# A change to a kernel

A Trainium2 kernel in raw Bass. Each change is traced through the code before it is run; then its result is given, and at the end why.

## The inputs

From the reference program:

~~~python
kernel_name = 'mk_xattn_seq_d1_seqx_r4_4a12cb'
~~~

The reference program's inputs, by name, type and shape:

~~~text
x: float32 [4, 512, 320]
ctx_2048: float32 [4, 512, 512]
fside_Bx4x4_0: float32 [4, 4, 4]
L0_xattn_w_q: float32 [320, 320]
L0_xattn_w_k: float32 [512, 320]
L0_xattn_w_v: float32 [512, 320]
L0_xattn_w_k_ip: float32 [512, 320]
L0_xattn_w_v_ip: float32 [512, 320]
L0_xattn_w_out: float32 [320, 320]
L0_xattn_b_out: float32 [320]
~~~

## The kernel

This version passes the check below. Parts that the changes do not touch are left out, as marked.

~~~python
import concourse.bass as bass
from concourse import mybir
from contextlib import ExitStack
def cross_attention_kernel(
    nc: bass.Bass,
    x: bass.AP,
    x_t: bass.AP,
    ctx_t: bass.AP,
    ctx_ip_t: bass.AP,
    bbox: bass.AP,
    w_q: bass.AP,
    w_k: bass.AP,
# ... lines 13 to 16 left out
    b_out: bass.AP,
    grid: bass.AP,
    eye: bass.AP,
# ... lines 20 to 26 stand in the diff
    B, S, D = x.shape
    C = ctx_t.shape[1]
    H, DH, NIP = 20, D // 20, 8
    T = ctx_t.shape[2] - NIP
    NEG = -10000.0
    GH = 4
    NG = H // GH
    NT = 4
    QT, KT = S // NT, T // NT
    HT = 128 // DH
# ... lines 37 to 55 stand in the diff
    PIECES = {"q": ND, "k": NC, "qk": NC, "v": NC, "f": ND, "vip": NC}
    NEXT = ("q", "k", "qk", "v")
    LAST = ("pt", "oip", "f")
    BEFORE_MX = [("q", 0), ("k", 0), ("q", 1), ("k", 1), ("qk", 2), ("kip", 0)]
    PROLOGUE = BEFORE_MX + [("v", i) for i in range(NT - 1)] + [("mt", 0), ("v", NT - 1)]
    WARM_UP = 4
    EPILOGUE = [("pt", 0), ("pt", 1)] + [("oip", i) for i in range(ND)]
    PROJ = [("q", 0), ("k", 0), ("q", 1), ("k", 1), ("qk", 2)]
    NP = len(PROJ)
    def plan(has_last, has_next):
        def kept(task):
            if task[0] in NEXT or task in (("mt", 0), ("ips", 0)):
                return has_next
            return has_last or task[0] not in LAST
# ... lines 70 to 80 stand in the diff
        return {at + c: (task, c) for at, task in plan(has_last, has_next).items()
                for c in range(PIECES.get(task[0], 1))}
    def by_end(has_last, has_next):
        return {at + PIECES.get(task[0], 1) - 1: task for at, task in plan(has_last, has_next).items()}
    def batch_of(task, b):
        if task[0] in NEXT or task in (("mt", 0), ("ips", 0)):
            return b + 1
        return b - 1 if task[0] in LAST else b
    class Turns:
# ... lines 90 to 94 left out
        def bank(self, task):
            return (self.place[task] + self.odd) % 2
        def uses(self, task):
            return self.half + (self.place[task] + self.odd) // 2
# ... lines 99 to 109 left out
    PRO = Turns(PROLOGUE, 0, 0)
# ... lines 111 to 114 left out
    with ctx:
        def sb(name, shape, dt=fp32):
            return ctx.enter_context(nc.sbuf_tensor(name, shape, dt))
        def pb(name):
            return ctx.enter_context(nc.psum_tensor(name, [128, 512], fp32))
        def sem(name):
            return ctx.enter_context(nc.semaphore(name))
        wq = sb("wq", [128, ND, D])
        wk = sb("wk", [128, NC, D])
        wv = sb("wv", [128, NC, D])
# ... lines 125 to 144 stand in the diff
        den = sb("den", [128, ND, S])
        denc = sb("denc", [128, 2, GH * S // 128])
        oT = sb("oT", [128, ND, S])
        xres = sb("xres", [128, NT, D])
        ob = sb("ob", [128, NT, D])
# ... lines 150 to 158 stand in the diff
        ips = sb("ips", [128, NT, H * NIP])
        ipp = sb("ipp", [128, NT, H * NIP])
        ipmax = sb("ipmax", [128, NT * H])
        ipden = sb("ipden", [128, NT * H])
        pT = sb("pT", [128, 2, S])
        boxes = sb("boxes", [128, B, 4, 4])
        gxy = sb("gxy", [128, NT, 2])
# ... lines 166 to 173 stand in the diff
        st_bank = [pb(f"st_bank{i}") for i in range(2)]
        mx_bank = [pb(f"mx_bank{i}") for i in range(2)]
        pv_bank = [pb(f"pv_bank{i}") for i in range(2)]
        work = [pb(f"work{i}") for i in range(2)]
        wide_bank = st_bank + mx_bank
        tail_bank = mx_bank + st_bank
        x_in, c_in, xres_in = sem("x_in"), sem("c_in"), sem("xres_in")
# ... lines 181 to 192 stand in the diff
        mx_done, mx_read = sem("mx_done"), sem("mx_read")
        m_step, m_parts = sem("m_step"), sem("m_parts")
        m_rows = sem("m_rows")
        st_done, exp_done, pv_done = sem("st_done"), sem("exp_done"), sem("pv_done")
        og_made, og_out = sem("og_made"), sem("og_out")
        placed = [sem(f"placed{t}") for t in range(ND)]
        den_in = [sem("den_in_even"), sem("den_in_odd")]
        den_inv, den_out, normed = sem("den_inv"), sem("den_out"), sem("normed")
        kip_first, kip_step, kip_parts, kip_out, kip_in = (sem("kip_first"), sem("kip_step"),
# ... lines 202 to 209 left out
        picked, tail_inverted, tail_normed, tail_made, tail_f, tail_ob = (
            sem("picked"), sem("tail_inverted"), sem("tail_normed"), sem("tail_made"),
            sem("tail_f"), sem("tail_ob"))
# ... lines 213 to 215 left out
        def _(sp):
            def ready(v):
                if not isinstance(v, int):
# ... lines 219 to 237 stand in the diff
                tile, r = (2 * t + kind, 0) if rows == 128 else (NP - 1, kind * rows)
                stack, width = (qst, S) if kind == 0 else (kst, T)
                stored_parts = ready(16 * (b + 1))
                if units_done is not None:
                    units_done = ready(units_done)
# ... lines 243 to 263 stand in the diff
                sp.dma_start(og_d[g].rearrange("j c d s -> (j c d) s"), og[:, g % 2]).then_inc(og_out, 16)
            def place_output(b, g, tn=None):
                n = NG * b + g
                t, r = g // 2, (g % 2) * GH * DH
                read = ("oip", t)
                over = g % 2 == 0 and tn is not None and tn.has(read)
                stored_group, uses = ready(16 * (n + 1)), ready(tn.uses(read) + 1) if over else None
# ... lines 271 to 275 left out
            def spread_den(b, g):
# ... lines 277 to 281 left out
                sp.dma_start(den[r:r + GH * DH, t, :],
                             den_d[g].unsqueeze(1).broadcast_to([GH, DH, S])).then_inc(placed[t], 16)
            def load_residual(b):
                if not (isinstance(b, int) and b == 0):
                    sp.wait_ge(stored, 16 * NT * b)
                sp.dma_start(xres[:, :, :], x[b].rearrange("(n p) d -> p n d", p=QT)).then_inc(xres_in, 16)
            def store_output(b, i, tn):
                sp.wait_ge(work_free[tn.bank(("f", i))], tn.uses(("f", i)) + 1)
# ... lines 290 to 302 stand in the diff
            def lay_blocks(heads):
                sp.wait_ge(vip_out, 16)
                sp.wait_ge(zeroed_p, 3)
# ... lines 306 to 309 left out
            def iteration(b, has_last, has_next):
# ... lines 311 to 317 left out
                if not has_next:
                    spread_den(b - 1, NG - 2)
                if has_last:
# ... lines 321 to 337 stand in the diff
                    store_ip_values(tn)
# ... lines 339 to 343 left out
                if has_next:
# ... lines 345 to 357 left out
                            store_output(b - 1, i, tn)
# ... lines 359 to 365 stand in the diff
                        lay_blocks(range(16, 20))
# ... lines 367 to 376 left out
            sp.dma_start(wq[0:TILES[-1][1], ND - 1, :], w_q[256:D]).then_inc(wq_in, 16)
            load_x(0)
# ... lines 379 to 392 stand in the diff
            fill_stacks(2, 0, None)
            stack_ip_keys()
            for t, rows in TILES:
# ... lines 396 to 402 stand in the diff
                sp.wait_ge(tail_ob, i + 1)
# ... lines 404 to 410 stand in the diff
                other = [t for t in tasks if tn.bank(t) != tn.bank(which)]
                if other:
                    last = max(other, key=lambda t: tn.place[t])
                    pe.wait_ge(work_free[tn.bank(last)], tn.uses(last) + 1)
            def piece(which, c, b, tn):
                kind, i = which
                bank = work[tn.bank(which)]
                uses = tn.uses(which)
# ... lines 419 to 421 left out
                if kind == "q":
                    if i == 0 and c == 0:
                        pe.wait_ge(x_in, 16 * ND * (b + 1))
                    last = nc.tensor.matmul(bank[:, :], wq[:, c, 128 * i:128 * (i + 1)],
                                            xT[:, c, :], start=(c == 0), stop=ends)
                elif kind == "k":
                    if i == 0 and c == 0:
                        pe.wait_ge(c_in, 16 * (b + 1))
                    last = nc.tensor.matmul(bank[:, :], wk[:, c, 128 * i:128 * (i + 1)],
                                            cT[:, c, :], start=(c == 0), stop=ends)
                elif kind == "qk":
# ... lines 433 to 435 left out
                    last = nc.tensor.matmul(bank[64:128, :], wk[:, c, 128 * i:D], cT[:, c, :],
                                            start=(c == 0), stop=ends)
                elif kind == "v":
                    last = nc.tensor.matmul(bank[0:KT, 0:D], cT[:, c, i * KT:(i + 1) * KT], wv[:, c, :],
# ... lines 440 to 455 stand in the diff
                    cols = min(128, H * NIP - 128 * i)
                    for n in range(NT):
                        last = nc.tensor.transpose(bank[0:cols, n * QT:(n + 1) * QT],
                                                   ipp[:, n, 128 * i:128 * i + cols], idf[:, :])
                elif kind == "oip":
# ... lines 461 to 463 left out
                    last = nc.tensor.matmul(bank[0:TILES[i][1], :], vb[:, i, 0:TILES[i][1]], pT[:, i // 2, :],
                                            start=True, stop=True)
                elif kind == "f":
# ... lines 467 to 469 left out
                    last = nc.tensor.matmul(bank[:, 0:D], oT[:, c, i * QT:(i + 1) * QT], wo[:, c, :],
                                            start=(c == 0), stop=ends)
                elif kind in ("den", "num"):
                    pe.wait_ge(og_made, NG * b + i + 1)
                    pe.wait_ge(pick_made, 1)
                    last = nc.tensor.matmul(bank[64:64 + GH * DH, :], pick[:, 1 if kind == "den" else 0, :],
                                            og[:, i % 2, :], start=True, stop=True)
                elif kind == "kip":
                    pe.wait_ge(cip_in, 16)
                    pe.wait_ge(wip_in, 16)
                    for t, rows in TILES:
                        for cc in range(NC):
                            last = nc.tensor.matmul(bank[0:rows, t * B * NIP:(t + 1) * B * NIP],
                                                    wip[:, cc, 128 * t:128 * t + rows], cipT[:, cc, :],
                                                    start=(cc == 0), stop=(cc == NC - 1))
                elif kind == "vip":
                    if c == 0:
                        pe.wait_ge(wip_in, 32)
                    last = nc.tensor.matmul(bank[0:B * NIP, 0:D], cipT[:, c, :], wip[:, c, :],
                                            start=(c == 0), stop=ends)
                if ends:
                    last.then_inc(work_done, 1)
            def task(which, b, tn):
                for c in range(PIECES.get(which[0], 1)):
                    piece(which, c, b, tn)
            def st(b, s, j, wide, first_wide):
                g, kt = s // NT, s % NT
# ... lines 497 to 503 stand in the diff
                    pe.wait_ge(exp_done, i - 3)
# ... lines 505 to 521 stand in the diff
                if kt == 0:
                    pe.wait_ge(values_made, NG * b + g + 1)
# ... lines 524 to 526 left out
                pe.wait_ge(exp_done, UNITS * b + (s + 1) * SLOTS)
                for j in range(GH):
                    last = nc.tensor.matmul(pv_bank[g % 2][32 * j:32 * (j + 1), :], vaug[:, kt, g * GH + j, :],
                                            P[:, s % 2, j, :], start=(kt == 0), stop=(kt == NT - 1))
                last.then_inc(pv_done, 1)
            def iteration(b, has_last, has_next):
                tn = turns(b, has_last, has_next)
                pieces = by_piece(has_last, has_next)
                for s in range(STEPS):
                    wide = not has_next and s >= WIDE
# ... lines 537 to 553 stand in the diff
                                pv(b - 1, STEPS - 1)
# ... lines 555 to 557 left out
            pe.wait_ge(zeroed_v, 1)
# ... lines 559 to 574 left out
            for u in range(NT, LEAD):
                for j in range(SLOTS):
                    mx(0, u, j)
# ... lines 578 to 584 stand in the diff
            pe.wait_ge(og_made, NG * B)
# ... lines 586 to 604 left out
        def _(act):
            def copy_out(dst, src, which, tn):
                nc.scalar.activation(dst, src, ACT.Copy).then_inc(work_free[tn.bank(which)], 1)
            def task(which, b, tn):
# ... lines 609 to 613 left out
                if which in PROJ:
# ... lines 615 to 621 stand in the diff
                    copy_out(vst[:, i, :], bank[0:KT, 0:D], which, tn)
# ... lines 623 to 630 stand in the diff
                    nc.scalar.activation(ips[:, :, i * GH * NIP:(i + 1) * GH * NIP],
                                         bank[:, 0:NT * GH * NIP].rearrange("p (n c) -> p n c", n=NT),
                                         ACT.Copy, scale=SCALE).then_inc(work_free[tn.bank(which)], 1)
                elif kind == "pt":
                    cols = min(128, H * NIP - 128 * i)
# ... lines 636 to 642 stand in the diff
            def exp(b, s, j, wide):
                i = UNITS * b + s * SLOTS + j
# ... lines 645 to 681 left out
            act.dma_start(gxy[:, :, :], grid.rearrange("(n p) c -> p n c", p=QT)).then_inc(box_in, 16)
# ... lines 683 to 685 left out
            for which in PROLOGUE:
                task(which, 0, PRO)
# ... lines 688 to 694 stand in the diff
        def _(dve):
            def task(which, b, tn):
# ... lines 697 to 699 left out
                bank = work[tn.bank(which)]
# ... lines 701 to 718 stand in the diff
                    dve.wait_ge(normed, ND * b + i + 1)
                    nc.vector.tensor_tensor(oT[0:rows, i, :], bank[0:rows, :], num[0:rows, i, :],
                                            ALU.add).then_inc(free, 1)
# ... lines 722 to 733 left out
                elif kind == "num":
                    dve.wait_ge(work_done, tn.done(which))
                    before = ("den", i)
                    dve.wait_ge(work_free[tn.bank(before)], tn.uses(before) + 1)
                    nc.vector.tensor_tensor(num[64:128, i // 2, :], bank[64:128, :], tail_inv[64:128, :],
                                            ALU.mult).then_inc(free, 1)
                elif kind == "kip":
# ... lines 741 to 777 stand in the diff
                    for i in (NT - 2, NT - 1):
                        dve.wait_ge(work_free[tn.bank(("v", i))], tn.uses(("v", i)) + 1)
                if isinstance(b, int) and b == 0:
                    dve.wait_ge(zeroed_p, 4)
                else:
                    dve.wait_ge(pv_done, STEPS * (b - 1) + NT * (g + 1))
# ... lines 784 to 831 left out
                            nc.vector.reciprocal(ipden[:, :], ipden[:, :]).then_inc(ip_inv, 1)
# ... lines 833 to 838 stand in the diff
                    nc.vector.tensor_tensor(
# ... lines 840 to 843 left out
            nc.vector.tensor_tensor(compared[:, 0], compared[:, 0], compared[:, 1], ALU.mult).then_inc(box_step, 1)
# ... lines 845 to 851 left out
            nc.vector.tensor_scalar(mask_rows[:, :, 4:8], inside, 1.0, -NEG, ALU.subtract, ALU.mult).then_inc(mask_made, 1)
            dve.wait_ge(box_step, 4 * B + 4)
            nc.vector.tensor_scalar(mask_rows[:, :, 0:4], anyin[:, :].unsqueeze(2).broadcast_to([128, B * NT, 4]),
                                    NEG, None, ALU.mult).then_inc(mask_made, 1)
# ... lines 856 to 862 stand in the diff
                for j in range(SLOTS):
                    row_max(0, u, j)
            cut_maxima(0, 0)
            for u in range(NT, LEAD):
                for j in range(SLOTS):
                    row_max(0, u, j)
# ... lines 869 to 875 stand in the diff
                q = slice(i * QT, (i + 1) * QT)
                nc.vector.reciprocal(tail_inv[0:rows, q], pv_bank[1][0:rows, q]).then_inc(tail_inverted, 1)
# ... lines 878 to 883 left out
                nc.vector.tensor_tensor(oT[0:rows, ND - 1, q], work[EPI.bank(("oip", ND - 1))][0:rows, q],
                                        tail_num[0:rows, q], ALU.add).then_inc(tail_made, 1)
# ... lines 886 to 888 left out
            rows = GH * DH
# ... lines 890 to 908 left out
            tail_output(2)
# ... lines 910 to 922 stand in the diff
                nc.gpsimd.tensor_tensor(out=num[0:rows, t], in0=num[0:rows, t], in1=den[0:rows, t],
                                        op=ALU.mult).then_inc(normed, 1)
            def add_bias(b):
                pool.wait_ge(xres_in, 16 * (b + 1))
                nc.gpsimd.tensor_tensor(out=xres[:, :, :], in0=xres[:, :, :],
                                        in1=bias[:, :].unsqueeze(1).broadcast_to([128, NT, D]),
                                        op=ALU.add).then_inc(res_made, 1)
            heads = ipp[:, :, :].rearrange("p n (h k) -> p (n h) k", k=NIP)
            def mask_scores(b, tn):
# ... lines 932 to 934 left out
                for n in range(NT):
                    last = nc.gpsimd.tensor_tensor(
# ... lines 937 to 948 left out
            def lay_ip_values(b, tn):
                if isinstance(b, int) and b == 0:
                    pool.wait_ge(vblocks_in, 16 * H)
                if tn.has(("oip", 2)):
                    pool.wait_ge(work_done, tn.done(("oip", 2)))
                nc.gpsimd.tensor_copy(vb[:, :, :], vblocks[:, b, :, :]).then_inc(vb_made, 1)
# ... lines 955 to 970 stand in the diff
                else:
# ... lines 972 to 979 left out
                else:
                    pool.wait_ge(placed[1], 64 * (b + 1) - 32)
# ... lines 982 to 1001 stand in the diff
        'L0_xattn_w_k_ip', 'L0_xattn_w_v_ip', 'L0_xattn_w_out', 'L0_xattn_b_out']
# ... lines 1003 to 1011 left out
        args.append(nc.dram_tensor(name, a.shape, _mybir.dt.from_np(a.dtype), kind="ExternalInput").ap())
# ... lines 1013 to 1021 left out
    width = next(w for w in range(int(seq ** 0.5), seq + 1) if seq % w == 0)
# ... lines 1023 to 1035 left out
~~~

## The check

Each version is built for the chip and then run in the instruction-level simulator with its race detector on. The run must end, and the outputs must be finite and agree with the reference within bounds. A version can fail by a data race, a semaphore race, a deadlock, NaN or inf, wrong values, a read of memory that it has not written, or a refusal by the build. The simulator fills memory that was never written with NaN and refuses most reads of bytes that still belong to an earlier tile. The race detector takes semaphore waits and drains, with what follows from them, as order. Queue order serves between TensorE's matmuls and transposes, except in the row-tile case below; on another engine it does not order a compute instruction's write after an earlier compute instruction's read, whatever the distance. It also counts as data races, when nothing orders them, two engines on one PSUM bank and 32-partition quadrant, reads included; two matmuls from different row tiles of one tiling mode into one bank and quadrant; and two Pool instructions in which different Q7 cores both read or both write the same 16 partitions, the cores being counted from each operand's start partition. A wait on an engine's compute instruction covers its earlier compute instructions. Most reads of SBUF or PSUM bytes last written under another tensor's name are refused, padding included.

## Change 1, to the kernel above

~~~diff
--- before.py
+++ after.py
@@ -20,7 +20,7 @@
     out: bass.AP,
 ):
     fp32 = mybir.dt.float32
-    bf16 = mybir.dt.bfloat16
+    f32r = mybir.dt.float32r
     ALU = mybir.AluOpType
     ACT = mybir.ActivationFunctionType
     AX = mybir.AxisListType
@@ -37,19 +37,22 @@
     NC = C // 128
     TILES = [(t, min(128, D - 128 * t)) for t in range((D + 127) // 128)]
     ND = len(TILES)
-    PAIRS = [(0, 0), (1, 0), (2, 0), (0, 1), (1, 1), (0, 2), (1, 2)]
+    PARTS = 2
+    PAIRS = [(0, 0), (0, 1), (1, 0)]
     SR = DH * len(PAIRS)
+    HALF = 64
+    FILLS = 2 * 2 * len(PAIRS)
     STEPS, SLOTS = NG * NT, GH
     UNITS = STEPS * SLOTS
     LEAD = 6
     WIDE = STEPS - LEAD + 1
     SCALE = float(DH) ** -0.5
     PLAN = {
-        1: ("q", 0), 4: ("k", 0), 8: ("pt", 0), 10: ("mt", 1), 11: ("ips", 1), 12: ("pt", 1),
-        13: ("q", 1), 16: ("k", 1), 21: ("oip", 0), 22: ("qk", 2), 26: ("mt", 2), 27: ("ips", 2),
-        29: ("oip", 1), 34: ("oip", 2), 36: ("f", 0), 39: ("f", 1), 42: ("mt", 3), 43: ("ips", 3),
-        44: ("v", 0), 48: ("v", 1), 52: ("v", 2), 58: ("mt", 4), 59: ("ips", 4), 60: ("v", 3),
-        66: ("f", 2), 70: ("f", 3), 74: ("mt", 0), 75: ("ips", 0),
+        1: ("q", 0), 4: ("k", 0), 8: ("pt", 0), 9: ("ips", 1), 10: ("mt", 1), 12: ("pt", 1),
+        13: ("q", 1), 16: ("k", 1), 20: ("ips", 2), 21: ("oip", 0), 22: ("qk", 2), 26: ("mt", 2),
+        29: ("oip", 1), 34: ("oip", 2), 35: ("ips", 3), 36: ("f", 0), 39: ("f", 1), 42: ("mt", 3),
+        44: ("v", 0), 48: ("v", 1), 52: ("v", 2), 57: ("ips", 4), 58: ("mt", 4), 60: ("v", 3),
+        66: ("f", 2), 70: ("f", 3), 73: ("ips", 0), 74: ("mt", 0),
     }
     FIRST = {21: ("ips_first", 0), 36: ("vip", 0)}
     ENDING = {69: ("den", NG - 2), 70: ("num", NG - 2)}
@@ -70,11 +73,12 @@
         kept_tasks = {at: task for at, task in PLAN.items() if kept(task)}
         if not has_last:
             kept_tasks.update(FIRST)
-            kept_tasks[29] = kept_tasks.pop(11)
+            kept_tasks[29] = kept_tasks.pop(9)
+            kept_tasks[33] = kept_tasks.pop(20)
         if not has_next:
             kept_tasks[44] = kept_tasks.pop(66)
             kept_tasks[48] = kept_tasks.pop(70)
-            kept_tasks[52] = kept_tasks.pop(59)
+            kept_tasks[52] = kept_tasks.pop(57)
             kept_tasks.update(ENDING)
         return kept_tasks
     def by_piece(has_last, has_next):
@@ -125,20 +129,17 @@
         wo = sb("wo", [128, ND, D])
         bias = sb("bias", [128, D])
         idf = sb("idf", [128, 128])
-        idb = sb("idb", [128, 128], bf16)
         pick = sb("pick", [128, 2, GH * DH])
         xT = sb("xT", [128, ND, S])
         cT = sb("cT", [128, NC, T + NIP])
-        parts = sb("parts", [128, NP, 3, S], bf16)
-        resid = sb("resid", [128, 2, S])
-        qst = sb("qst", [128, H, S], bf16)
-        kst = sb("kst", [128, H, T], bf16)
+        parts = sb("parts", [128, NP, PARTS, S])
+        qst = sb("qst", [128, H // 2, S])
+        kst = sb("kst", [128, H // 2, T])
         vst = sb("vst", [KT, NT, D])
         vaug = sb("vaug", [KT, NT, H, 2 * DH])
-        mrow = sb("mrow", [128, GH * NT])
-        mres = sb("mres", [128, GH * NT])
-        mparts = sb("mparts", [128, 3 * GH * NT], bf16)
-        mT = sb("mT", [3 * GH * NT, 128], bf16)
+        mrow = sb("mrow", [128, 2, GH * NT])
+        mparts = sb("mparts", [128, 2, PARTS, GH // 2 * NT])
+        mT = sb("mT", [PARTS * GH * NT, 128])
         P = sb("P", [KT, 2, GH, S])
         og = sb("og", [128, 2, S])
         num = sb("num", [128, ND, S])
@@ -150,9 +151,9 @@
         tail_inv = sb("tail_inv", [128, S])
         tail_num = sb("tail_num", [128, S])
         cipT = sb("cipT", [128, NC, B * NIP])
-        kipr = sb("kipr", [128, ND, B * NIP])
-        kipp = sb("kipp", [128, 3, ND, B * NIP], bf16)
-        kipst = sb("kipst", [SR, H, B * NIP], bf16)
+        kipp = sb("kipp", [128, PARTS, ND, B * NIP])
+        kipst = sb("kipst", [128, H // 2, B, 2 * NIP])
+        spare = sb("spare", [1, 1])
         vips = sb("vips", [B * NIP, D])
         vblocks = sb("vblocks", [128, B, ND, 128])
         vb = sb("vb", [128, ND, 128])
@@ -166,8 +167,8 @@
         compared = sb("compared", [128, 4, B * NT * 4])
         anyin = sb("anyin", [128, B * NT])
         mask = sb("mask", [128, B, NT, NIP])
-        parts_d = nc.dram_tensor("parts_scratch", [NP, 3, 128, S], bf16, kind="Internal").ap()
-        kip_d = nc.dram_tensor("kip_scratch", [3, D, B * NIP], bf16, kind="Internal").ap()
+        parts_d = nc.dram_tensor("parts_scratch", [NP, PARTS, 128, S], fp32, kind="Internal").ap()
+        kip_d = nc.dram_tensor("kip_scratch", [PARTS, D, B * NIP], fp32, kind="Internal").ap()
         vip_d = nc.dram_tensor("vip_scratch", [B * NIP, D], fp32, kind="Internal").ap()
         den_d = nc.dram_tensor("den_scratch", [NG, GH, S], fp32, kind="Internal").ap()
         og_d = nc.dram_tensor("og_scratch", [NG, GH, 2, DH, S], fp32, kind="Internal").ap()
@@ -181,12 +182,10 @@
         wq_in, wk_in, wv_in, wo_in = sem("wq_in"), sem("wk_in"), sem("wv_in"), sem("wo_in")
         wip_in, eye_in, box_in, cip_in, bias_in = (sem("wip_in"), sem("eye_in"), sem("box_in"),
                                                    sem("cip_in"), sem("bias_in"))
-        zeroed_v, zeroed_p, idb_made = sem("zeroed_v"), sem("zeroed_p"), sem("idb_made")
+        zeroed_v, zeroed_p = sem("zeroed_v"), sem("zeroed_p")
         work_done = sem("work_done")
         work_free = [sem(f"work_free{i}") for i in range(2)]
         first_part = sem("first_part")
-        parts_made = sem("parts_made")
-        second_part = sem("second_part")
         parts_out = [sem(f"parts_out{i}") for i in range(NP)]
         stacked = [sem(f"stacked{t}") for t in range(ND)]
         values_made = sem("values_made")
@@ -219,19 +218,17 @@
                     sp.lower_val(v)
                 return v
             def after_next(b):
-                if isinstance(b, int):
-                    return b + 2
-                return (b + 2 - b // (B - 2)).with_bounds(min_val=3, max_val=B - 1)
+                return b + 2
             def load_x(b):
                 for t, rows in TILES:
                     sp.dma_start(xT[0:rows, t, :], x_t[b, 128 * t:128 * t + rows]).then_inc(x_in, 16)
             def load_ctx(b):
                 sp.dma_start(cT[:, :, :], ctx_t[b].rearrange("(c p) n -> p c n", p=128)).then_inc(c_in, 16)
-            def store_parts(i, b):
-                cut, read = ready(NP * b + i + 1), ready(16 * 2 * len(PAIRS) * b)
-                sp.wait_ge(parts_made, cut)
-                if not (isinstance(b, int) and b == 0):
-                    sp.wait_ge(stacked[i // 2], read)
+            def store_parts(i, b, tn):
+                which = PROJ[i]
+                sp.wait_ge(work_free[tn.bank(which)], tn.uses(which) + 1)
+                if b > 0:
+                    sp.wait_ge(stacked[i // 2], 16 * FILLS * b)
                 sp.dma_start(parts_d[i].rearrange("i r s -> r i s"), parts[:, i]).then_inc(parts_out[i], 16)
             def fill_stack(kind, t, b, units_done):
                 rows = TILES[t][1]
@@ -243,21 +240,29 @@
                 sp.wait_ge(parts_out[tile], stored_parts)
                 if units_done is None:
                     sp.wait_ge(zeroed_p, 2)
+                    sp.wait_ge(zeroed_v, 7)
                 else:
                     sp.wait_ge(st_done, units_done)
+                pairs_of_heads = slice(t * HT // 2, (t * HT + rows // DH) // 2)
                 for slot, pair in enumerate(PAIRS):
-                    sp.dma_start(
-                        stack[slot * DH:(slot + 1) * DH, t * HT:t * HT + rows // DH, :],
-                        parts_d[tile, pair[kind], r:r + rows, 0:width].rearrange("(h d) s -> d h s", d=DH),
-                    ).then_inc(stacked[t], 16)
+                    for odd in range(2):
+                        at = odd * HALF + slot * DH
+                        sp.dma_start(
+                            stack[at:at + DH, pairs_of_heads, :],
+                            parts_d[tile, pair[kind], r:r + rows, 0:width].rearrange(
+                                "(h two d) s -> two d h s", two=2, d=DH)[odd],
+                        ).then_inc(stacked[t], 16)
             def fill_stacks(t, b, units_done):
                 fill_stack(0, t, b, units_done)
                 fill_stack(1, t, b, units_done)
             def put_maxima(g, tn):
                 which = ("mt", g)
                 sp.wait_ge(work_free[tn.bank(which)], tn.uses(which) + 1)
-                sp.dma_start(qst[SR:SR + 3, g * GH:(g + 1) * GH, :].rearrange("i h s -> i (h s)"),
-                             mT[:, :]).then_inc(m_rows, 16)
+                rows = PARTS * GH // 2 * NT
+                for odd in range(2):
+                    at = odd * HALF + SR
+                    sp.dma_start(qst[at:at + PARTS, g * GH // 2:(g + 1) * GH // 2, :].rearrange("i h s -> i (h s)"),
+                                 mT[odd * rows:(odd + 1) * rows, :]).then_inc(m_rows, 16)
             def store_group(b, g):
                 n = NG * b + g
                 sp.wait_ge(og_made, n + 1)
@@ -290,13 +295,18 @@
                 sp.dma_start(out[b, i * QT:(i + 1) * QT], ob[:, i]).then_inc(stored, 16)
             def stack_ip_keys():
                 sp.wait_ge(kip_parts, 1)
+                sp.wait_ge(zeroed_v, 8)
                 for t, rows in TILES:
                     sp.dma_start(kip_d[:, 128 * t:128 * t + rows].rearrange("i r m -> r i m"),
                                  kipp[0:rows, :, t]).then_inc(kip_out, 16)
                 sp.wait_ge(kip_out, 16 * ND)
                 for slot, pair in enumerate(PAIRS):
-                    sp.dma_start(kipst[slot * DH:(slot + 1) * DH, :, :],
-                                 kip_d[pair[1]].rearrange("(h d) m -> d h m", d=DH)).then_inc(kip_in, 16)
+                    for odd in range(2):
+                        at = odd * HALF + slot * DH
+                        for c in range(B):
+                            sp.dma_start(kipst[at:at + DH, :, c, odd * NIP:(odd + 1) * NIP],
+                                         kip_d[pair[1], :, c * NIP:(c + 1) * NIP].rearrange(
+                                             "(h two d) m -> two d h m", two=2, d=DH)[odd]).then_inc(kip_in, 16)
             def store_ip_values(tn):
                 sp.wait_ge(work_free[tn.bank(("vip", 0))], tn.uses(("vip", 0)) + 1)
                 sp.dma_start(vip_d, vips[:, :]).then_inc(vip_out, 16)
@@ -321,17 +331,18 @@
                     spread_den(b - 1, NG - 1)
                     fill_stacks(2, b, UNITS * b)
                 if has_next:
-                    store_parts(0, b + 1)
-                    store_parts(1, b + 1)
+                    store_parts(0, b + 1, tn)
+                    store_parts(1, b + 1, tn)
                 put_maxima(2, tn)
                 store_group(b, 0)
                 place_output(b, 0, tn)
                 if has_next:
                     fill_stacks(0, b + 1, UNITS * b + 8 * SLOTS)
                     for i in range(2, NP):
-                        store_parts(i, b + 1)
+                        store_parts(i, b + 1, tn)
                     sp.wait_ge(work_done, tn.done(("qk", 2)))
-                    load_x(after_next(b))
+                    if after_next(b) < B:
+                        load_x(after_next(b))
                 spread_den(b, 0)
                 put_maxima(3, tn)
                 if not has_last:
@@ -359,7 +370,8 @@
                     put_maxima(0, tn)
                     place_output(b, 3, tn)
                     sp.wait_ge(work_done, tn.done(("v", NT - 1)))
-                    load_ctx(after_next(b))
+                    if after_next(b) < B:
+                        load_ctx(after_next(b))
                     if has_last:
                         store_output(b - 1, NT - 1, tn)
                     if not has_last:
@@ -379,14 +391,14 @@
             load_ctx(0)
             sp.dma_start(cipT[:, :, :], ctx_ip_t.rearrange("(c p) m -> p c m", p=128)).then_inc(cip_in, 16)
             sp.dma_start(idf[:, :], eye).then_inc(eye_in, 16)
-            store_parts(0, 0)
-            store_parts(1, 0)
+            store_parts(0, 0, PRO)
+            store_parts(1, 0, PRO)
             fill_stacks(0, 0, None)
             for i in range(2, NP):
-                store_parts(i, 0)
+                store_parts(i, 0, PRO)
             fill_stacks(1, 0, None)
             put_maxima(0, PRO)
-            sp.wait_ge(m_rows, 16)
+            sp.wait_ge(m_rows, 32)
             load_x(1)
             sp.wait_ge(work_done, PRO.done(("v", NT - 1)))
             load_ctx(1)
@@ -396,7 +408,7 @@
                 sp.dma_start(wo[0:rows, t, :], w_out[128 * t:128 * t + rows]).then_inc(wo_in, 16)
             sp.dma_start(bias[:, :], b_out.unsqueeze(0).broadcast_to([128, D])).then_inc(bias_in, 16)
             iteration(0, False, True)
-            with sp.Fori(1, B - 1) as b:
+            for b in range(1, B - 1):
                 iteration(b, True, True)
             iteration(B - 1, True, False)
             for i in range(NT):
@@ -404,7 +416,7 @@
                 sp.dma_start(out[B - 1, i * QT:(i + 1) * QT], ob[:, i]).then_inc(stored, 16)
             sp.wait_ge(stored, 16 * NT * B)
             for t in range(ND):
-                sp.wait_ge(stacked[t], 16 * 2 * len(PAIRS) * B)
+                sp.wait_ge(stacked[t], 16 * FILLS * B)
         @block.tensor
         def _(pe):
             def taken(tasks, which, tn):
@@ -440,16 +452,17 @@
                                             start=(c == 0), stop=ends)
                 elif kind == "mt":
                     pe.wait_ge(m_parts, NG * b + i + 1)
-                    last = nc.tensor.matmul(bank[0:3 * GH * NT, 0:128], mparts[:, :], idb[:, :], start=True, stop=True)
+                    last = nc.tensor.transpose(bank[0:PARTS * GH * NT, 0:128],
+                                               mparts[:, :, :, :].rearrange("p o i c -> p (o i c)"), idf[:, :])
                 elif kind in ("ips", "ips_first"):
                     if kind == "ips_first":
-                        pe.wait_ge(kip_in, 16 * len(PAIRS))
+                        pe.wait_ge(kip_in, 16 * 2 * B * len(PAIRS))
                     for n in range(NT):
-                        for j in range(GH):
-                            h = i * GH + j
-                            last = nc.tensor.matmul(bank[:, (n * GH + j) * NIP:(n * GH + j + 1) * NIP],
-                                                    qst[0:SR, h, n * QT:(n + 1) * QT],
-                                                    kipst[:, h, bass.ds(NIP * b, NIP)],
+                        for j in range(0, GH, 2):
+                            both = (i * GH + j) // 2
+                            last = nc.tensor.matmul(bank[:, (n * GH + j) * NIP:(n * GH + j + 2) * NIP],
+                                                    qst[:, both, n * QT:(n + 1) * QT].bitcast(f32r),
+                                                    kipst[:, both, b, :].bitcast(f32r),
                                                     start=True, stop=True)
                 elif kind == "pt":
                     pe.wait_ge(ip_probs, b + 1)
@@ -497,7 +510,7 @@
                 h = g * GH + j
                 i = UNITS * b + s * SLOTS + j
                 if kt == 0 and j == 0:
-                    pe.wait_ge(m_rows, 16 * (NG * b + g + 1))
+                    pe.wait_ge(m_rows, 32 * (NG * b + g + 1))
                 if first_wide and j >= 2:
                     pe.wait_ge(mx_read, UNITS * (b + 1))
                 elif wide and not first_wide:
@@ -505,17 +518,21 @@
                 elif not (isinstance(i, int) and i < 2):
                     pe.wait_ge(exp_done, i - 1)
                 bank = wide_bank[j] if wide else st_bank[j % 2]
-                nc.tensor.matmul(bank[0:KT, :], kst[:, h, kt * KT:(kt + 1) * KT], qst[:, h, :],
+                at = j % 2 * HALF
+                nc.tensor.matmul(bank[0:KT, :], kst[at:at + SR + PARTS, h // 2, kt * KT:(kt + 1) * KT].bitcast(f32r),
+                                 qst[at:at + SR + PARTS, h // 2, :].bitcast(f32r),
                                  start=True, stop=True).then_inc(st_done, 1)
             def mx(b, u, j):
                 g, n = u // NT, u % NT
-                h = g * GH + j
+                h = g * GH + (j ^ 1)
                 i = UNITS * b + u * SLOTS + j
                 if n == 0 and j == 0 and g % 2 == 0:
-                    pe.wait_ge(stacked[g // 2], 16 * 2 * len(PAIRS) * (b + 1))
+                    pe.wait_ge(stacked[g // 2], 16 * FILLS * (b + 1))
                 if not (isinstance(i, int) and i < 2):
                     pe.wait_ge(mx_read, i - 1)
-                nc.tensor.matmul(mx_bank[j % 2][:, 0:T], qst[0:SR, h, n * QT:(n + 1) * QT], kst[0:SR, h, :],
+                at = h % 2 * HALF
+                nc.tensor.matmul(mx_bank[j % 2][:, 0:T], qst[at:at + SR, h // 2, n * QT:(n + 1) * QT].bitcast(f32r),
+                                 kst[at:at + SR, h // 2, :].bitcast(f32r),
                                  start=True, stop=True).then_inc(mx_done, 1)
             def pv(b, s):
                 g, kt = s // NT, s % NT
@@ -537,17 +554,19 @@
                     if not has_next and s == STEPS - 1:
                         for which in EPILOGUE[:2]:
                             task(which, b, EPI)
-                    for j in range(SLOTS):
-                        st(b, s, j, wide, wide and s == WIDE)
-                        u = s + LEAD
-                        if u < STEPS:
-                            mx(b, u, j)
-                        elif has_next:
-                            mx(b + 1, u - STEPS, j)
-                        if s * SLOTS + j in pieces:
-                            which, c = pieces[s * SLOTS + j]
-                            piece(which, c, batch_of(which, b), tn)
-                        if j == (3 if wide else 1):
+                    u = s + LEAD
+                    for first in range(0, SLOTS, 2):
+                        for j in (first, first + 1):
+                            st(b, s, j, wide, wide and s == WIDE)
+                            if u < STEPS:
+                                mx(b, u, j)
+                            elif has_next:
+                                mx(b + 1, u - STEPS, j)
+                        for j in (first, first + 1):
+                            if s * SLOTS + j in pieces:
+                                which, c = pieces[s * SLOTS + j]
+                                piece(which, c, batch_of(which, b), tn)
+                        if first == (2 if wide else 0):
                             if s > 0:
                                 pv(b, s - 1)
                             elif has_last:
@@ -578,7 +597,7 @@
                     if u == NT:
                         piece(("v", NT - 1), j, 0, PRO)
             iteration(0, False, True)
-            with pe.Fori(1, B - 1) as b:
+            for b in range(1, B - 1):
                 iteration(b, True, True)
             iteration(B - 1, True, False)
             task(("oip", 1), B - 1, EPI)
@@ -615,7 +634,7 @@
                     n = PROJ.index(which)
                     if not (isinstance(b, int) and b == 0):
                         act.wait_ge(parts_out[n], 16 * b)
-                    nc.scalar.activation(parts[:, n, 0, :], bank[:, :], ACT.Copy).then_inc(first_part, 1)
+                    nc.scalar.activation(parts[:, n, 0, :].bitcast(f32r), bank[:, :], ACT.Copy).then_inc(first_part, 1)
                 elif kind == "v":
                     if i == 0 and not (isinstance(b, int) and b == 0):
                         act.wait_ge(values_made, NG * b)
@@ -623,8 +642,8 @@
                 elif kind == "mt":
                     n = NG * b + i
                     if not (isinstance(n, int) and n == 0):
-                        act.wait_ge(m_rows, 16 * n)
-                    copy_out(mT[:, :], bank[0:3 * GH * NT, 0:128], which, tn)
+                        act.wait_ge(m_rows, 32 * n)
+                    copy_out(mT[:, :], bank[0:PARTS * GH * NT, 0:128], which, tn)
                 elif kind in ("ips", "ips_first"):
                     if not (isinstance(b, int) and b == 0):
                         act.wait_ge(ip_masked, b)
@@ -636,7 +655,7 @@
                     copy_out(pT[0:cols, i, :], bank[0:cols, :], which, tn)
                 elif kind == "kip":
                     for t, rows in TILES:
-                        nc.scalar.activation(kipp[0:rows, 0, t], bank[0:rows, t * B * NIP:(t + 1) * B * NIP],
+                        nc.scalar.activation(kipp[0:rows, 0, t].bitcast(f32r), bank[0:rows, t * B * NIP:(t + 1) * B * NIP],
                                              ACT.Copy).then_inc(kip_first, 1)
                 elif kind == "vip":
                     copy_out(vips[:, :], bank[0:B * NIP, 0:D], which, tn)
@@ -688,7 +707,7 @@
                 if which == ("v", 0):
                     act.dma_start(wip[:, :, :], w_v_ip.rearrange("(c p) d -> p c d", p=128)).then_inc(wip_in, 16)
             iteration(0, False, True)
-            with act.Fori(1, B - 1) as b:
+            for b in range(1, B - 1):
                 iteration(b, True, True)
             iteration(B - 1, True, False)
         @block.vector
@@ -701,18 +720,9 @@
                 free = work_free[tn.bank(which)]
                 if which in PROJ:
                     p = PROJ.index(which)
-                    n = NP * b + p
-                    dve.wait_ge(first_part, n + 1)
-                    if not (isinstance(n, int) and n < 2):
-                        dve.wait_ge(parts_made, n if p == 0 else n - 1)
-                    nc.vector.tensor_tensor(resid[:, p % 2, :], bank[:, :], parts[:, p, 0, :],
+                    dve.wait_ge(first_part, NP * b + p + 1)
+                    nc.vector.tensor_tensor(parts[:, p, 1, :].bitcast(f32r), bank[:, :], parts[:, p, 0, :],
                                             ALU.subtract).then_inc(free, 1)
-                    dve.wait_ge(free, tn.uses(which) + 1)
-                    nc.vector.tensor_copy(parts[:, p, 1, :], resid[:, p % 2, :]).then_inc(second_part, 1)
-                    if tn is PRO and p < 2:
-                        dve.wait_ge(second_part, n + 1)
-                        nc.vector.tensor_tensor(parts[:, p, 2, :], resid[:, p % 2, :], parts[:, p, 1, :],
-                                                ALU.subtract).then_inc(parts_made, 1)
                 elif kind == "oip":
                     rows = TILES[i][1]
                     dve.wait_ge(work_done, tn.done(which))
@@ -741,37 +751,29 @@
                     w = B * NIP
                     dve.wait_ge(kip_first, ND)
                     for t, rows in TILES:
-                        nc.vector.tensor_tensor(kipr[0:rows, t], bank[0:rows, t * w:(t + 1) * w],
-                                                kipp[0:rows, 0, t], ALU.subtract).then_inc(kip_step, 1)
-                    dve.wait_ge(kip_step, ND)
-                    for t, rows in TILES:
-                        nc.vector.tensor_copy(kipp[0:rows, 1, t], kipr[0:rows, t]).then_inc(kip_step, 1)
-                    dve.wait_ge(kip_step, 2 * ND)
-                    for t, rows in TILES:
-                        last = nc.vector.tensor_tensor(kipp[0:rows, 2, t], kipr[0:rows, t], kipp[0:rows, 1, t], ALU.subtract)
+                        last = nc.vector.tensor_tensor(kipp[0:rows, 1, t].bitcast(f32r), bank[0:rows, t * w:(t + 1) * w],
+                                                       kipp[0:rows, 0, t], ALU.subtract)
                         if t < ND - 1:
                             last.then_inc(kip_step, 1)
                     last.then_inc(kip_parts, 1)
                     dve.wait_ge(kip_parts, 1)
-                    nc.vector.memset(kipr[0:1, 0, 0:1], 0.0).then_inc(free, 1)
+                    dve.wait_ge(kip_step, ND - 1)
+                    nc.vector.memset(spare[0:1, 0:1], 0.0).then_inc(free, 1)
             def row_max(b, u, j):
                 n = u % NT
                 i = UNITS * b + u * SLOTS + j
                 dve.wait_ge(mx_done, i + 1)
-                nc.vector.tensor_reduce(mrow[:, j * NT + n:j * NT + n + 1], mx_bank[j % 2][:, 0:T],
+                head = j ^ 1
+                at = (head % 2 * 2 + head // 2) * NT + n
+                nc.vector.tensor_reduce(mrow[:, (NG * b + u // NT) % 2, at:at + 1], mx_bank[j % 2][:, 0:T],
                                         axis=AX.X, op=ALU.max).then_inc(mx_read, 1)
             def cut_maxima(b, g):
                 n = NG * b + g
-                w = GH * NT
+                rows = mrow[:, n % 2, :].rearrange("p (o c) -> p o c", o=2)
                 dve.wait_ge(mx_read, UNITS * b + (g + 1) * NT * SLOTS)
-                nc.vector.tensor_scalar(mparts[:, 0:w], mrow[:, :], -1.0, None, ALU.mult).then_inc(m_step, 1)
-                dve.wait_ge(m_step, 3 * n + 1)
-                nc.vector.scalar_tensor_tensor(out=mres[:, :], in0=mrow[:, :], scalar=-1.0, in1=mparts[:, 0:w],
-                                               op0=ALU.mult, op1=ALU.subtract).then_inc(m_step, 1)
-                dve.wait_ge(m_step, 3 * n + 2)
-                nc.vector.tensor_copy(mparts[:, w:2 * w], mres[:, :]).then_inc(m_step, 1)
-                dve.wait_ge(m_step, 3 * n + 3)
-                nc.vector.tensor_tensor(mparts[:, 2 * w:3 * w], mres[:, :], mparts[:, w:2 * w],
+                nc.vector.tensor_copy(mparts[:, :, 0, :].bitcast(f32r), rows).then_inc(m_step, 1)
+                dve.wait_ge(m_step, n + 1)
+                nc.vector.tensor_tensor(mparts[:, :, 1, :].bitcast(f32r), rows, mparts[:, :, 0, :],
                                         ALU.subtract).then_inc(m_parts, 1)
             def lay_values(b, g, tn):
                 if g == 0:
@@ -833,6 +835,9 @@
             nc.vector.memset(pT[:, 1, :], 0.0).then_inc(zeroed_v, 1)
             for padded in (xT, wq, wo, oT):
                 nc.vector.memset(padded[TILES[-1][1]:128, ND - 1, :], 0.0).then_inc(zeroed_v, 1)
+            for at in (32, HALF + 32):
+                nc.vector.memset(qst[at:at + 32, :, :].rearrange("p h s -> p (h s)"), 0.0).then_inc(zeroed_v, 1)
+            nc.vector.memset(kipst[:, :, :, :].rearrange("p h b m -> p (h b m)"), 0.0).then_inc(zeroed_v, 1)
             dve.wait_ge(box_in, 32)
             for e, (corner, axis, op) in enumerate(((0, 0, ALU.is_ge), (1, 1, ALU.is_ge), (2, 0, ALU.is_le), (3, 1, ALU.is_le))):
                 for b in range(B):
@@ -856,7 +861,6 @@
             for which in BEFORE_MX:
                 task(which, 0, PRO)
             dve.wait_ge(eye_in, 16)
-            nc.vector.tensor_copy(idb[:, :], idf[:, :]).then_inc(idb_made, 1)
             nc.vector.tensor_copy(pick[:, :, :].rearrange("p c (j d) -> p c j d", j=GH),
                                   idf[:, :].rearrange("p (j c d) -> p c j d", c=2, d=DH)).then_inc(pick_made, 1)
             for u in range(NT):
@@ -869,7 +873,7 @@
             for g in range(NG):
                 lay_values(0, g, PRO)
             iteration(0, False, True)
-            with dve.Fori(1, B - 1) as b:
+            for b in range(1, B - 1):
                 iteration(b, True, True)
             iteration(B - 1, True, False)
             def tail_invert(i):
@@ -910,13 +914,6 @@
             tail_output(3)
         @block.gpsimd
         def _(pool):
-            def cut(p, b, tn):
-                n = NP * b + p
-                pool.wait_ge(second_part, n + 1)
-                if not (isinstance(b, int) and b == 0):
-                    pool.wait_ge(parts_out[p], 16 * b)
-                nc.gpsimd.tensor_tensor(out=parts[:, p, 2, :], in0=resid[:, p % 2, :], in1=parts[:, p, 1, :],
-                                        op=ALU.subtract).then_inc(parts_made, 1)
             def normalise(b, t):
                 rows = TILES[t][1]
                 pool.wait_ge(placed[t], (b + 1) * (64 if t < 2 else 32))
@@ -955,16 +952,8 @@
             def iteration(b, has_last, has_next):
                 tn = turns(b, has_last, has_next)
                 if has_last:
-                    if not has_next:
-                        normalise(b - 1, 2)
-                        add_bias(b - 1)
-                if has_next:
-                    for p in range(NP):
-                        cut(p, b + 1, tn)
-                        if p == 1 and has_last:
-                            normalise(b - 1, 2)
-                        if p == 2 and has_last:
-                            add_bias(b - 1)
+                    normalise(b - 1, 2)
+                    add_bias(b - 1)
                 if has_next:
                     normalise(b, 0)
                     mask_scores(b, tn)
@@ -982,20 +971,17 @@
                     nc.gpsimd.tensor_tensor(out=num[0:GH * DH, 1], in0=num[0:GH * DH, 1], in1=den[0:GH * DH, 1],
                                             op=ALU.mult).then_inc(normed, 1)
                     add_bias(b)
-            pair_of_ones = 1.0 + 0x3F80 / 2.0 ** 23
-            nc.gpsimd.memset(qst[96:128, :, :].rearrange("p h s -> p (h s)").bitcast(fp32), 0.0).then_inc(zeroed_p, 1)
-            nc.gpsimd.memset(kst[96:128, :, :].rearrange("p h s -> p (h s)").bitcast(fp32), pair_of_ones).then_inc(zeroed_p, 1)
+            for at in (32, HALF + 32):
+                nc.gpsimd.memset(kst[at:at + 32, :, :].rearrange("p h s -> p (h s)"), -1.0).then_inc(zeroed_p, 1)
             pool.wait_ge(zeroed_p, 2)
             nc.gpsimd.memset(vblocks[:, :, :, :].rearrange("p b t c -> p (b t c)"), 0.0).then_inc(zeroed_p, 1)
             pool.wait_ge(zeroed_p, 3)
             nc.gpsimd.memset(vaug[:, :, :, :].rearrange("p n h c -> p (n h c)"), 1.0).then_inc(zeroed_p, 1)
             pool.wait_ge(zeroed_p, 4)
-            for p in range(2, NP):
-                cut(p, 0, PRO)
             pool.wait_ge(bias_in, 16)
             pool.wait_ge(mask_made, 2)
             iteration(0, False, True)
-            with pool.Fori(1, B - 1) as b:
+            for b in range(1, B - 1):
                 iteration(b, True, True)
             iteration(B - 1, True, False)
 _INS = ['fside_Bx4x4_0', 'L0_xattn_w_q', 'L0_xattn_w_k', 'L0_xattn_w_v',
~~~

### Trace

1. The hunks, in order.
- Constants: `f32r` replaces `bf16`; `PARTS = 2`, three `PAIRS`, `HALF`, `FILLS`. `PLAN` moves each `ips` ahead of its `mt`; `plan` moves positions 9, 20 and 57.
- Buffers: `parts`, `qst`, `kst`, `mT`, `kipp`, `kipst` become fp32, with heads paired on partitions 0 and 64. `mrow` gets two slots. `resid`, `mres`, `kipr`, `idb` go and `spare` comes. The DRAM scratch becomes fp32.
- Semaphores: `parts_made`, `second_part` and `idb_made` go.
- SP: `store_parts` waits on `work_free`; there are six fills per stack, two maxima DMAs, key DMAs per batch and guarded prefetches.
- PE: `mt` becomes a transpose, `ips` uses K=128, `st`/`mx` use row halves, and pieces follow each pair of slots.
- ACT, DVE: a two-part cut and new memsets. Pool: `cut` goes and `kst` is preset to -1. All `Fori` loops become Python loops.

2. Shapes. `TILES[-1][1]` rows meet `w_q[256:D]`; `bank[64:128]` and `GH * DH` at 64 give D=320, DH=16, ND=3, NP=5, HT=8. `SR`=48, so `st` spans partitions 0..49 and 64..113, and `FILLS`=12. S is 512, from the full-bank matmul. STEPS=20, UNITS=80, WIDE=15.

3. Are all bytes of `qst` written before a K=128 `ips` reads them? Slots 0 to 2 fill rows 0..47 and 64..111. The memsets at 32 and 96 zero 32 rows each beforehand, leaving 50..63 and 114..127 zero and 48, 49 for maxima. `kipst` is zeroed whole, so those rows contribute nothing. `zeroed_v` counts 1 + 4 + 2 = 7 before the first fills and 8 before the `kipst` DMAs, matching both waits. `kst` rows 32..63 and 96..127 are preset to -1 by two memsets (`zeroed_p` 2); slot 2 overwrites 16 of them in each half. `mparts` now holds +max, so rows 48 and 49 subtract it: the sign agrees.

4. `ips` now reads the maxima rows. Does `put_maxima` race with it? In middle batches `ips` 1..4 sit at 9, 20, 35, 57 and `mt` at 10, 26, 42, 58; the next batch's 0 is 73 against 74. `put_maxima` waits on the copy of `mt`, which follows the transpose and so covers the earlier `ips`. The previous batch's maxima DMA was already awaited by PE's `m_rows` wait. In batch 0, `ips_first` 0 is at 21, `ips` 1 at 29 and `ips` 2 at 33, after their `mt`. PE has by then waited `m_rows` at units 0, 16 and 32: 32, 64, 96. Closed, and 33 is just past 32.

5. Are the stacks overwritten under a reader? Tile 0 of b+1 waits `st_done` at `UNITS * b + 32`, whose last unit is 31. The latest `ips` on tile 0 is unit 29, issued after slots 0 and 1 of step 7 and before slots 2 and 3. It is covered. Fill readiness: `mx` waits `stacked[g // 2]` at 16·12·(b+1), from 3 pairs × 2 parities × 2 kinds. For tile 2 that is unit 40, before `ips` 4 at 57, or 52 in the last batch.

6. PLAN collisions, with NC=4 fitting the spacing: `k` 16..19, `ips` 20, `oip` 21, `qk` 22..25. The first batch has `ips` at 29 and 33, free of `vip` 36..39. The last has `f` 44..46 and 48..50, `ips` 52. `f` 3 ends at 72, before 73. No key is lost.

7. Row tiles. `st` puts even j on partitions 0 into bank 0 and odd j on 64 into bank 1. `mx` takes head j^1, so bank 0 always receives half 64 and bank 1 half 0. Each bank keeps one row tile. Wide `st` j=2 puts half 0 into `mx_bank[0]`, but `first_wide` waits `mx_read` at `UNITS * (b + 1)`, which follows every `mx` through its reader. Closed.

8. Maxima. `mrow` column (head%2·2+head//2)·4+n splits as o, c. The transpose gives row o·16+i·8+c. The DMA takes 16 rows per parity into [2, 2·512], in flat order i, h, n, element: correct, 16·128 = 2·1024. Is the `mrow` slot rewritten while the cut still reads it? Group n+2 begins `mx` at units 8, 24, 40, 56, 72, after the matching `mt` at (previous) 74, 10, 26, 42, 58. PE waited `m_parts` there, and DVE sees `mx_done`. `mparts` closes similarly: group 2 ends its `mx` by unit 23, past `mt` 1 at 10. `m_step` counts one per cut.

9. Cutting. ACT writes part 0 after `parts_out`; DVE waits `first_part`, writes part 1 and raises `free`. SP's `work_free` wait therefore covers both parts. The two engines' bank reads are ordered by `first_part`. The DVE inputs are one PSUM and one SBUF tensor, which is legal. With `resid` gone, its waits go with it. The three kept products drop only the low×low term.

10. Image keys. `kip_step` reaches ND-1=2, `kip_parts` 1, and both are awaited before the memset of `spare` frees the bank. The DMA [16,10,8] matches its source; the count is 16·6·B, equal to the `ips_first` wait. Output columns (n·4+j)·8, width 16, hold heads j and j+1 in order.

11. `idb` is gone: who orders `idf` for the transpose? DVE waits `eye_in` before the first cut, and PE waits `m_parts`. The 32-row fp32 output fits the bank.

12. Deadlock from grouping pieces? A piece of slot 0 now follows `st`/`mx` of slot 1, which need counts i-1, that is, units up to slot -1. ACT and DVE have passed those before waiting for that piece. `mt` 10, 26, 42, 58 still precede groups at 16, 32, 48, 64. Pool without `cut` only waits less; `normalise(b - 1, 2)` and `add_bias(b - 1)` keep their own waits.

13. Unrolling: `after_next(b) < B` skips only unread prefetches. `x_in` reaches 16·3·B and `c_in` 16·B, as PE needs. The body of `turns` is left out; its integer use already occurs for the first and last batches.

14. Space: `parts` grows 5120 B and `resid` plus `idb` return 4352 B; `qst` and `kst` keep their size. The key buffers add about 272·B. The total cannot be formed, but growth is small.

15. Legality of f32r: operands start at 0 or 64 with 48, 50 or 128 rows, and both sides are bitcast. Cut results are written as f32r, while DMAs and memsets deliver fp32 copies of those values or 0 and -1. Whether the builder demands more of the producer, the Trainium skill does not say; this is the residual risk.

16. No fault found. The riskiest new access is `ips` reading the maxima rows, closed by the moved positions and `pe.wait_ge(m_rows, 32 * (NG * b + g + 1))`. The forecast is a pass, with a build refusal over f32r the main alternative.

Verdict before the run: it passes the check (chance of passing: 77 in 100).

### Result

The version passed the check. It also gave the right result on a Trainium2 chip.

## Why change 1 passed

A near version failed with a data race:

~~~text
PsumBankConflict: PSUM bank conflict (core 0): PE WRITE(work0) and the earlier PE WRITE(work0) both use PSUM bank 6, partitions 0-31, and nothing orders them: the earlier instruction is PE instruction #154 and engine PE is only synchronized with PE instructions through #147. PSUM collision: two Tensor Engine matmuls from different row tiles (stationary operands at SBUF partitions 0 and 64, tiling mode 64x128) write the same PSUM bank quadrant (partitions 0-127 and 0-127) without ordering. The PE array runs different row tiles of one tiling mode concurrently; on trn2 this is NRT error 1004 (PSUM_COLLISION) at 4 or more fp32 columns per matmul and silently wrong sums at 1-2 columns.
[cut]
~~~

From that version to this one:

~~~diff
--- before.py
+++ after.py
@@ -49,9 +49,9 @@
     SCALE = float(DH) ** -0.5
     PLAN = {
-        1: ("q", 0), 4: ("k", 0), 8: ("pt", 0), 10: ("mt", 1), 11: ("ips", 1), 12: ("pt", 1),
-        13: ("q", 1), 16: ("k", 1), 21: ("oip", 0), 22: ("qk", 2), 26: ("mt", 2), 27: ("ips", 2),
-        29: ("oip", 1), 34: ("oip", 2), 36: ("f", 0), 39: ("f", 1), 42: ("mt", 3), 43: ("ips", 3),
-        44: ("v", 0), 48: ("v", 1), 52: ("v", 2), 58: ("mt", 4), 59: ("ips", 4), 60: ("v", 3),
-        66: ("f", 2), 70: ("f", 3), 74: ("mt", 0), 75: ("ips", 0),
+        1: ("q", 0), 4: ("k", 0), 8: ("pt", 0), 9: ("ips", 1), 10: ("mt", 1), 12: ("pt", 1),
+        13: ("q", 1), 16: ("k", 1), 20: ("ips", 2), 21: ("oip", 0), 22: ("qk", 2), 26: ("mt", 2),
+        29: ("oip", 1), 34: ("oip", 2), 35: ("ips", 3), 36: ("f", 0), 39: ("f", 1), 42: ("mt", 3),
+        44: ("v", 0), 48: ("v", 1), 52: ("v", 2), 57: ("ips", 4), 58: ("mt", 4), 60: ("v", 3),
+        66: ("f", 2), 70: ("f", 3), 73: ("ips", 0), 74: ("mt", 0),
     }
     FIRST = {21: ("ips_first", 0), 36: ("vip", 0)}
@@ -74,9 +74,10 @@
         if not has_last:
             kept_tasks.update(FIRST)
-            kept_tasks[29] = kept_tasks.pop(11)
+            kept_tasks[29] = kept_tasks.pop(9)
+            kept_tasks[33] = kept_tasks.pop(20)
         if not has_next:
             kept_tasks[44] = kept_tasks.pop(66)
             kept_tasks[48] = kept_tasks.pop(70)
-            kept_tasks[52] = kept_tasks.pop(59)
+            kept_tasks[52] = kept_tasks.pop(57)
             kept_tasks.update(ENDING)
         return kept_tasks
@@ -152,5 +153,5 @@
         cipT = sb("cipT", [128, NC, B * NIP])
         kipp = sb("kipp", [128, PARTS, ND, B * NIP])
-        kipst = sb("kipst", [128, H // 2, B * NIP])
+        kipst = sb("kipst", [128, H // 2, B, 2 * NIP])
         spare = sb("spare", [1, 1])
         vips = sb("vips", [B * NIP, D])
@@ -240,4 +241,5 @@
                 if units_done is None:
                     sp.wait_ge(zeroed_p, 2)
+                    sp.wait_ge(zeroed_v, 7)
                 else:
                     sp.wait_ge(st_done, units_done)
@@ -294,4 +296,5 @@
             def stack_ip_keys():
                 sp.wait_ge(kip_parts, 1)
+                sp.wait_ge(zeroed_v, 8)
                 for t, rows in TILES:
                     sp.dma_start(kip_d[:, 128 * t:128 * t + rows].rearrange("i r m -> r i m"),
@@ -301,6 +304,8 @@
                     for odd in range(2):
                         at = odd * HALF + slot * DH
-                        sp.dma_start(kipst[at:at + DH, :, :],
-                                     kip_d[pair[1]].rearrange("(h two d) m -> two d h m", two=2, d=DH)[odd]).then_inc(kip_in, 16)
+                        for c in range(B):
+                            sp.dma_start(kipst[at:at + DH, :, c, odd * NIP:(odd + 1) * NIP],
+                                         kip_d[pair[1], :, c * NIP:(c + 1) * NIP].rearrange(
+                                             "(h two d) m -> two d h m", two=2, d=DH)[odd]).then_inc(kip_in, 16)
             def store_ip_values(tn):
                 sp.wait_ge(work_free[tn.bank(("vip", 0))], tn.uses(("vip", 0)) + 1)
@@ -452,11 +457,11 @@
                 elif kind in ("ips", "ips_first"):
                     if kind == "ips_first":
-                        pe.wait_ge(kip_in, 16 * 2 * len(PAIRS))
+                        pe.wait_ge(kip_in, 16 * 2 * B * len(PAIRS))
                     for n in range(NT):
-                        for j in range(GH):
-                            h, at = i * GH + j, j % 2 * HALF
-                            last = nc.tensor.matmul(bank[:, (n * GH + j) * NIP:(n * GH + j + 1) * NIP],
-                                                    qst[at:at + SR, h // 2, n * QT:(n + 1) * QT].bitcast(f32r),
-                                                    kipst[at:at + SR, h // 2, NIP * b:NIP * (b + 1)].bitcast(f32r),
+                        for j in range(0, GH, 2):
+                            both = (i * GH + j) // 2
+                            last = nc.tensor.matmul(bank[:, (n * GH + j) * NIP:(n * GH + j + 2) * NIP],
+                                                    qst[:, both, n * QT:(n + 1) * QT].bitcast(f32r),
+                                                    kipst[:, both, b, :].bitcast(f32r),
                                                     start=True, stop=True)
                 elif kind == "pt":
@@ -831,4 +836,7 @@
             for padded in (xT, wq, wo, oT):
                 nc.vector.memset(padded[TILES[-1][1]:128, ND - 1, :], 0.0).then_inc(zeroed_v, 1)
+            for at in (32, HALF + 32):
+                nc.vector.memset(qst[at:at + 32, :, :].rearrange("p h s -> p (h s)"), 0.0).then_inc(zeroed_v, 1)
+            nc.vector.memset(kipst[:, :, :, :].rearrange("p h b m -> p (h b m)"), 0.0).then_inc(zeroed_v, 1)
             dve.wait_ge(box_in, 32)
             for e, (corner, axis, op) in enumerate(((0, 0, ALU.is_ge), (1, 1, ALU.is_ge), (2, 0, ALU.is_le), (3, 1, ALU.is_le))):
~~~

The place most likely to break is the `ips` task, which writes four heads of one group into one `work` bank. Heads now sit in halves at partitions 0 and 64. The near version took `qst[at:at + SR, h // 2, ...]` with `at = j % 2 * HALF`, so neighbouring matmuls came from row tiles 0 and 64 and wrote one bank. The message names this: two PE writes to work0, "stationary operands at SBUF partitions 0 and 64, tiling mode 64x128". Of the pieces printed that write a `work` bank, only `ips` took operands from partition 64, so the pair comes from an `ips` task. The message numbers only the earlier of the two matmuls, #154.

This version reads `qst[:, both, ...]` over all 128 partitions, so no second row tile exists. The heads are kept apart by `kipst[:, both, b, :]`: each parity fills only its own 8 columns, and the memset zeroes the rest. Rows 50..63 and 114..127 of `qst` are zeroed too, and the `zeroed_v` waits order the fills. Because the K=128 read now includes the maxima rows, `ips` was moved ahead of `mt` in `PLAN`.

The deciding rule is in the Trainium skill's PSUM page, the check and the message alike: different row tiles of one tiling mode may not write one bank and quadrant unordered. `st` and `mx` keep one half per bank because the parity of `j` picks both the bank and the half, with the halves swapped in `mx` by `h = g * GH + (j ^ 1)`; the wide `st`, which puts the other half into `mx_bank`, first waits on `mx_read`.

The trace in hindsight. Steps 3, 4 and 7 decided it. Step 7 applied the row-tile rule to `st` and `mx` only; the `ips` bank, where the near version failed, was covered as a K=128 read in steps 3 and 4 and by its columns in step 10, never as a row-tile question. Step 13 rested on the left-out body of `turns`, and step 14 on a total that cannot be formed. The pass settles the f32r legality doubt of step 15 for this build, and the chip run gave the right result.

To carry over. When heads are packed into partition halves, check every matmul group that writes one PSUM bank for operands from different row tiles; if a full-height read with zero blocks is used instead, check who zeroes or last wrote every added row.
